# A change to a kernel

A Trainium2 kernel in raw Bass. Each change is traced through the code before it is run; then its result is given, and at the end why.

## The inputs

The reference program's inputs, by name, type and shape:

~~~text
x: float32 [128, 128, 128]
adj: float32 [128, 128, 128]
L0_gnn_Wq: float32 [128, 128]
L0_gnn_bq: float32 [128]
L0_gnn_Wk: float32 [128, 128]
L0_gnn_bk: float32 [128]
L0_gnn_Wv: float32 [128, 128]
L0_gnn_bv: float32 [128]
L0_gnn_Wo: float32 [128, 128]
L0_gnn_bo: float32 [128]
L0_ffn_Wr: float32 [128, 8]
L0_ffn_W1s: float32 [128, 512]
L0_ffn_b1s: float32 [512]
L0_ffn_W2s: float32 [512, 128]
L0_ffn_b2s: float32 [128]
L0_ffn_W1p: float32 [8, 128, 512]
L0_ffn_b1p: float32 [8, 512]
L0_ffn_W2p: float32 [8, 512, 128]
L0_ffn_b2p: float32 [8, 128]
~~~

## The kernel

This version passes the check below. Parts that the changes do not touch are left out, as marked.

~~~python
from contextlib import ExitStack
import concourse.bass as bass
from concourse import mybir
ALU = mybir.AluOpType
ACT = mybir.ActivationFunctionType
AX_X = mybir.AxisListType.X
F32 = mybir.dt.float32
U32 = mybir.dt.uint32
I32 = mybir.dt.int32
F16 = mybir.dt.float16
BF16 = mybir.dt.bfloat16
P = 128
NT = 128
GT = 4
NG = NT // GT
H = 8
HD = 16
VW = 2 * HD
HH = H // 2
NEG = -9000000000000000.0
EPS = 1e-5
E = 8
EA = E + 1
FC = 4
F = FC * P
TOP = 2
SHARED = E
UT = GT * P
WHOLE = TOP * NT * P // UT - E
HALF = UT // 2
NU = WHOLE + (TOP * NT * P - WHOLE * UT) // HALF + E
ROW = P + 2
REGION = NT * P + UT
assert REGION % P == 0 and (E - 1) * REGION // P + NT <= 2048
BLANK = E * REGION
SENT = NG - 3
KEPT = NG
SCALE_COLS = (NT + 1) * E
XS = 64.0
WS = 64.0
HS = 16.0
def attention_phase(nc, ctx, d, x_res, x_rows, row_words, logits, rt, row_sent, xT_dram, slots_dram):
    def sb(name, shape, dt=F32):
        return ctx.enter_context(nc.sbuf_tensor(name, shape, dt))
    def ps(name, shape, dt=F32):
        return ctx.enter_context(nc.psum_tensor(name, shape, dt))
    def sem(name):
        return ctx.enter_context(nc.semaphore(name))
    ident = sb("ident", [P, P])
    ident16 = sb("ident16", [P, P], F16)
    identb = sb("identb", [P, P], BF16)
    ones = sb("ones", [P, P])
    wq, wk, wv, wo = (sb(n, [P, P]) for n in ("wq", "wk", "wv", "wo"))
    wr = sb("wr", [P, E])
    wr64 = sb("wr64", [P, E])
    wr16 = sb("wr16", [P, 2, E], F16)
# ... lines 57 to 71 left out
    QT = sb("QT", [P, 2, GT * P])
    KT = sb("KT", [P, 2, 2, GT * P])
    V = sb("V", [P, 2, GT, H, VW])
# ... lines 75 to 94 left out
    S = ps("S", [P, 4, 512])
    PT = ps("PT", [P, HH, P])
    OD = ps("OD", [P, 512])
    ON = ps("ON", [P, 512])
    M0 = ps("M0", [P, 512])
    S_heads = S[:, :, 0:2 * P].rearrange("p r (e k) -> p r e k", e=2)
    RANK = ON[:, H * VW:H * VW + GT * E].rearrange("p (j e) -> p j e", e=E)
# ... lines 102 to 113 left out
    def wait(eng, name, count):
        if not (isinstance(count, int) and count <= 0):
            eng.wait_ge(s[name], count)
    def set_up(eng, g):
        if not isinstance(g, int):
            eng.wait_ge(prep, 4)
    LAST_ROWS = {NG - 2: xnT, NG - 1: QT[:, 1]}
    def rows16(g):
        if isinstance(g, int) and g in LAST_ROWS:
            return LAST_ROWS[g][:, :].bitcast(F16).rearrange("p (j a c) -> p j a c", j=GT, a=2)
        return x16[:]
    def has(g, off=0, n=NG):
        return not isinstance(g, int) or 0 <= g - off < n
    M0_ORDER = [("aT", 2, "aT_sb"), ("out", 2, "x2_done"), ("xT", -1, "xT_sb"),
                ("Q", -1, "q_sb"), ("K", -1, "k_sb"), ("V", -1, "v_sb"), ("lg", 3, "lg_sb")]
    LAST = {(NG - 2, "aT"): S[:, 0], (NG - 2, "out"): S[:, 1], (NG - 1, "aT"): S[:, 2], (NG - 1, "out"): S[:, 3]}
    def last_bank(g, task):
        return LAST.get((g, task), M0) if isinstance(g, int) else M0
    def m0_free(pe, task, g):
        at = [t[0] for t in M0_ORDER].index(task)
        while True:
            at -= 1
            if at < 0:
                at, g = len(M0_ORDER) - 1, g - 1
                if isinstance(g, int) and g < -1:
                    return
            _, off, emptied = M0_ORDER[at]
            if has(g, off):
                wait(pe, emptied, g - off + 1)
                return
# ... lines 144 to 147 left out
    def rows_turned(eng, g):
        if isinstance(g, int) and g in last_turned:
            eng.wait_ge(last_turned[g], GT * 16)
        else:
            wait(eng, "x2T_in", (g + 1) * GT * 16)
    NCONST = 13
# ... lines 154 to 157 left out
    def _(sp):
# ... lines 159 to 166 left out
        def load_x(g, q):
            if not isinstance(g, int) or g >= 2:
                sp.wait_ge(x_loaded[q], g // 2 * 16 if isinstance(g, int) else (g - q) * 8)
            sp.dma_start(x_res[:, bass.ds(g * GT, GT), :],
                         d["x"][bass.ds(g * GT, GT)].rearrange("b t c -> t b c")).then_inc(x_loaded[q], 16)
        def load_adj(g, q):
            wait(sp, "mask_ready", g - 1)
            sp.dma_start(adj[:, q], d["adj"][bass.ds(g * GT, GT)].rearrange("b t c -> t b c")).then_inc(adj_loaded[q], 16)
        def store_xT(g, q):
            rows_turned(sp, g)
            sp.dma_start(xT_dram[bass.ds(g, 1)].rearrange("o p a t -> p o a t"),
                         xT[:, q].unsqueeze(1)).then_inc(xT_stored[q], 16)
        def keep_rows(g):
            wait(sp, "split_done", g + 1)
            sp.dma_start(x_rows[:, bass.ds(g * GT, GT), 0:2 * P], rows16(g).rearrange("p j a c -> p j (a c)"))\
                .then_inc(s["rows_kept"], 16)
        def turn_rows(g, q):
            done = last_turned[g] if isinstance(g, int) and g in last_turned else s["x2T_in"]
            for j in range(GT):
                sp.dma_start_transpose(xT[:, q, :, j * P:(j + 1) * P], rows16(g)[:, j].rearrange("p a c -> p (a c)"))\
                    .then_inc(done, 16)
# ... lines 188 to 233 left out
    def pair_blocks(eng, step):
        step(-1, 1)
        step(0, 0)
        step(1, 1)
        step(2, 0)
        step(3, 1)
        with eng.Fori(2, NG // 2 - 1) as r:
            step(2 * r, 0)
            step(2 * r + 1, 1)
        step(NG - 2, 0)
        step(NG - 1, 1)
    @nc_block.gpsimd
    def _(pool):
# ... lines 247 to 253 left out
        def norm1(g, q):
# ... lines 255 to 261 left out
            pool.tensor_tensor(xn[:], xg, mv1[:, q, :, 0:1].to_broadcast([P, GT, P]),
                               ALU.subtract).then_inc(s["xc1_done"], 1)
            wait(pool, "rs1_done", g + 1)
            wait(pool, "xc1_done", g + 1)
# ... lines 266 to 273 left out
        def split(g):
# ... lines 275 to 279 left out
            pool.tensor_tensor(xc2[:], x_res[:, bass.ds(g * GT, GT), :], mv2[:, :, 0:1].to_broadcast([P, GT, P]),
                               ALU.subtract).then_inc(s["xc2_done"], 1)
            wait(pool, "rs2_done", g + 1)
            wait(pool, "xc2_done", g + 1)
# ... lines 284 to 296 left out
            wait(pool, "xs2_done", g + 1)
            pool.tensor_copy(rows[:, :, 0], xc2[:]).then_inc(s["hi_done"], 1)
            wait(pool, "hi_done", g + 1)
            pool.tensor_tensor(rows[:, :, 1], xc2[:], rows[:, :, 0], ALU.subtract).then_inc(s["split_done"], 1)
        def mask(g, q):
            pool.wait_ge(adj_loaded[q], (g // 2 + 1) * 16)
            wait(pool, "s_ps", (g - 1) * GT)
            pool.tensor_scalar(negmask[:, q], adj[:, q], 0.0, NEG, ALU.is_le, ALU.mult).then_inc(s["mask_ready"], 1)
        def scatter(g, j, paced=None):
            if paced is not None and paced < NT:
                wait(pool, "s_ps", paced + 1)
            wait(pool, "slot_ready", g + 1)
            wait(pool, "rows_kept", 16 * (g + 1))
            if g:
                pool.wait_ge(row_sent[j], 16 * g)
            pool.indirect_dma_start(slots_dram, bass.IndirectOffsetOnAxis(ap=rt.pair_slot[:, g * GT + j, 0:1], axis=0),
                                    row_words[:, g * GT + j, :], None).then_inc(row_sent[j], 16)
# ... lines 314 to 338 left out
    def _(dve):
# ... lines 340 to 347 left out
        dve.wait_ge(prep, 9)
        dve.tensor_tensor(wr16[:, 1], wr64[:], wr16[:, 0], ALU.subtract).then_inc(prep, 1)
        dve.wait_ge(ids_set, 1)
        dve.tensor_scalar(phase, distance, E - 1, None, ALU.bitwise_and).then_inc(scan_steps, 1)
# ... lines 352 to 363 left out
        def stats1(g, q):
            set_up(dve, g)
            dve.wait_ge(x_loaded[q], (g // 2 + 1) * 16 if isinstance(g, int) else (g - q) * 8 + 16)
            wait(dve, "xn_ready", g - 1)
            wait(dve, "aggr1", g)
            for j in range(GT):
                last = dve.bn_stats(bn1[:, j, :], x_res[:, g * GT + j, :])
            last.then_inc(s["bn1_done"], 1)
        def gather1(g, q):
            wait(dve, "bn1_done", g + 1)
            if not isinstance(g, int):
                dve.memset(turn[:], 0.0)
            for j in range(GT):
                last = dve.bn_aggr(mv1[:, q, j, :], bn1[:, j, :])
            last.then_inc(s["aggr1"], 1)
        def keep_K(g, q):
            wait(dve, "k_ps", g + 1)
            dve.tensor_scalar(KT[:, q, 0], M0[:, :], parity[:, 0:1], kb[:, 0:1], ALU.mult, ALU.add).then_inc(s["k_even"], 1)
        def residual(g, bank=M0):
            wait(dve, "out_ps", g + 1)
            wait(dve, "bias_added", g + 1)
            xg = x_res[:, bass.ds(g * GT, GT), :]
            dve.tensor_tensor(xg, bank[:, :].rearrange("p (j c) -> p j c", j=GT), xg, ALU.add).then_inc(s["x2_done"], 1)
        def stats2(g):
            set_up(dve, g)
            wait(dve, "x2_done", g + 1)
            wait(dve, "aggr2", g)
            for j in range(GT):
                last = dve.bn_stats(bn2[:, j, :], x_res[:, g * GT + j, :])
            last.then_inc(s["bn2_done"], 1)
        def gather2(g):
            set_up(dve, g)
            wait(dve, "bn2_done", g + 1)
            wait(dve, "xs2_done", g)
            for j in range(GT):
                last = dve.bn_aggr(mv2[:, j, :], bn2[:, j, :])
            last.then_inc(s["aggr2"], 1)
        def normalise(t, g, q, j):
            wait(dve, "on_ps", t + 1)
            wait(dve, "norm_done", t)
            dve.reciprocal(rden[:], ON_heads[:, :, HD]).then_inc(s["rec_done"], 1)
            wait(dve, "rec_done", t + 1)
            if j == 0:
                wait(dve, "aT_ps", g - 1)
            dve.tensor_tensor(attn[:, q, j], ON_heads[:, :, 0:HD], rden[:].unsqueeze(2).to_broadcast([P, H, HD]),
                              ALU.mult).then_inc(s["norm_done"], 1)
        def softmax_shift(t, b):
            wait(dve, "s_ps", t + 1)
            wait(dve, "sub_done", t)
            dve.tensor_reduce(smax[:].rearrange("p (r e) -> p r e", e=2), S_heads, AX_X, ALU.max).then_inc(s["max_done"], 1)
            wait(dve, "max_done", t + 1)
            wait(dve, "pt_ps", 2 * (t - 1))
            dve.tensor_tensor(probs[:, b].rearrange("p (r e) k -> p r e k", e=2), S_heads,
                              smax[:].rearrange("p (r e) -> p r e", e=2).unsqueeze(3).to_broadcast([P, 4, 2, P]),
                              ALU.subtract).then_inc(s["sub_done"], 1)
        def choose(g, q):
            set_up(dve, g)
# ... lines 421 to 439 left out
        def place(g, q, turned):
            wait(dve, "rank_ps", g + 1)
            wait(dve, "on_ps", turned)
            dve.tensor_tensor(eq[:], RANK, pick[:, q, 0:GT], ALU.mult).then_inc(s["slot_terms"], 1)
            with nc.allow_low_precision(reason="whole numbers up to 2048"):
                dve.tensor_reduce(count[:, 1 - q], pick[:, q].rearrange("p j e -> p e j"), AX_X, ALU.add).then_inc(s["counted"], 1)
            set_up(dve, g)
            wait(dve, "slot_terms", g + 1)
            with nc.allow_low_precision(reason="whole numbers below 2 ** 24"):
                dve.tensor_reduce(rt.pair_slot[:, bass.ds(g * GT, GT), 0], eq[:], AX_X, ALU.add).then_inc(s["slot_ready"], 1)
# ... lines 450 to 496 left out
    def _(act):
        act.wait_ge(prep, 8)
        def evac(task, g, q):
            if task == "xT":
                wait(act, "xT_ps", g + 1)
                act.activation(xnT[:], M0[:, :], ACT.Copy).then_inc(s["xT_sb"], 1)
            elif task == "Q":
                wait(act, "q_ps", g + 1)
                act.activation(QT[:, q], M0[:, :], ACT.Identity, bias=qb[:], scale=0.25).then_inc(s["q_sb"], 1)
            elif task == "K":
                wait(act, "k_ps", g + 1)
                wait(act, "k_even", g + 1)
                act.activation(KT[:, q, 1], M0[:, :], ACT.Identity, bias=kb[:, 1:2],
                               scale=parity[:, 1:2]).then_inc(s["k_sb"], 1)
            elif task == "V":
                wait(act, "v_ps", g + 1)
                act.activation(V[:, q, :, :, 0:HD].rearrange("p j h c -> p (j h) c"),
                               M0[:, :].rearrange("p (j c) -> p j c", c=HD), ACT.Copy).then_inc(s["v_sb"], 1)
            elif task == "aT":
                wait(act, "aT_ps", g + 1)
                act.activation(attnT[:], last_bank(g, task)[:, :], ACT.Copy).then_inc(s["aT_sb"], 1)
            elif task == "lg":
                set_up(act, g)
                wait(act, "lg_ps", g + 1)
                act.activation(logits[:, bass.ds(g * GT, GT), :], M0[:, 0:GT * E].rearrange("p (j e) -> p j e", e=E),
                               ACT.Copy, scale=1.0 / (XS * WS)).then_inc(s["lg_sb"], 1)
        def keep_transposed(t, half):
            wait(act, "pt_ps", 2 * t + half + 1)
            if half == 0:
                wait(act, "pv_ps", t - 1)
            return PT[:, :, :]
        def step(g, q):
            for j in range(GT):
# ... lines 530 to 534 left out
                if has(t, 1, NT):
                    act.activation(pT[:, (j - 1) % 2, 0:HH], keep_transposed(t - 1, 0), ACT.Copy).then_inc(s["pt_sb"], 1)
                if a and has(a[1]):
                    evac(*a)
                if has(t, 1, NT):
                    act.activation(pT[:, (j - 1) % 2, HH:H], keep_transposed(t - 1, 1), ACT.Copy).then_inc(s["pt_sb"], 1)
                if has(t, 0, NT):
                    wait(act, "sub_done", t + 1)
                    pr = probs[:, j % 2]
                    act.activation(pr, pr, ACT.Exp).then_inc(s["exp_done"], 1)
                if has(t, 2, NT):
                    wait(act, "pv_ps", t - 1)
                    act.activation(oT[:], OD[:, 0:2 * P].rearrange("p (a t) -> p a t", a=2), ACT.Copy).then_inc(s["o_sb"], 1)
        def drain():
            evac("lg", NG - 4, 0)
            act.activation(pT[:, 1, 0:HH], keep_transposed(NT - 1, 0), ACT.Copy).then_inc(s["pt_sb"], 1)
            evac("aT", NG - 2, 0)
            act.activation(pT[:, 1, HH:H], keep_transposed(NT - 1, 1), ACT.Copy).then_inc(s["pt_sb"], 1)
            for t in (NT - 2, NT - 1):
                wait(act, "pv_ps", t + 1)
                act.activation(oT[:], OD[:, 0:2 * P].rearrange("p (a t) -> p a t", a=2), ACT.Copy).then_inc(s["o_sb"], 1)
            evac("aT", NG - 1, 1)
            for g in range(NG - 3, NG):
                evac("lg", g, g % 2)
# ... lines 559 to 561 left out
    def _(pe):
# ... lines 563 to 565 left out
        def m0_task(task, g, q, step_g):
# ... lines 567 to 572 left out
            elif task in "QK":
                m0_free(pe, task, step_g)
                mm = pe.matmul(M0[:, :], (wq if task == "Q" else wk)[:], xnT[:], start=True, stop=True)
                mm.then_inc(s["q_ps" if task == "Q" else "k_ps"], 1)
            elif task == "V":
                m0_free(pe, task, step_g)
# ... lines 579 to 611 left out
        def rank(g, q, tiles):
            wait(pe, "pick_done", g + 1)
            wait(pe, "counted", g + 1)
            wait(pe, "norm_done", tiles)
            pe.matmul(RANK, rt.before[:], pick[:, q, 0:GT], start=True, stop=False)
            pe.matmul(RANK, rt.ones[:], pick[:, q, GT].unsqueeze(1).to_broadcast([P, GT, E]), start=False, stop=False)
            for j in range(GT - 1):
                mm = pe.matmul(RANK[:, j + 1:GT], rt.ones[:], pick[:, q, j].unsqueeze(1).to_broadcast([P, GT - 1 - j, E]),
                               start=False, stop=j == GT - 2)
            mm.then_inc(s["rank_ps"], 1)
# ... lines 622 to 677 left out
        def turn_probs(half):
            if half == 0:
                wait(pe, "exp_done", NT)
                wait(pe, "pt_sb", 2 * (NT - 1))
            else:
                wait(pe, "pt_sb", 2 * (NT - 1) + 1)
            for h in range(HH):
                mm = pe.transpose(PT[:, h], probs[:, 1, half * HH + h], ident[:])
            mm.then_inc(s["pt_ps"], 1)
        def turn_output(t):
            wait(pe, "o_sb", t + 1)
            wait(pe, "norm_done", t)
            for a in range(2):
                mm = pe.transpose(ON[:, a * P:(a + 1) * P], oT[:, a], ident[:])
            mm.then_inc(s["on_ps"], 1)
        def times_V(t):
            wait(pe, "pt_sb", 2 * (t + 1))
            wait(pe, "o_sb", t)
            for a in range(2):
                for r in range(HH):
                    mm = pe.matmul(OD[VW * r:VW * r + VW, a * P:(a + 1) * P], V[:, 1, t % GT, HH * a + r],
                                   pT[:, t % 2, HH * a + r], start=True, stop=True)
            mm.then_inc(s["pv_ps"], 1)
# ... lines 701 to 718 left out
def router_phase(nc, ctx, d, f, rt, logits, row_words, row_sent, xT_dram, slots_dram):
    def sb(name, shape, dt=F32):
        return ctx.enter_context(nc.sbuf_tensor(name, shape, dt))
    def sem(name):
        return ctx.enter_context(nc.semaphore(name))
    CH = 8
    CT = NT // CH
# ... lines 726 to 730 left out
    NB = EA * FC
    bias_rows = sb("bias_rows", [NB, P])
    R = f.Y[:, :].rearrange("p b j c -> p b (j c)")
# ... lines 734 to 747 left out
    def _(sp):
        sp.dma_start(f.hid[:, 0], d["W1s"]).then_inc(w_loaded[0], 16)
        sp.dma_start(f.hid[:, 1].rearrange("p (c d) -> p c d", c=FC),
                     d["W2s"].rearrange("(c p) d -> p c d", p=P)).then_inc(w_loaded[1], 16)
        sp.dma_start(f.ident[:], d["ident"]).then_inc(c_loaded, 16)
        sp.dma_start(bias_rows[0:E * FC], d["b1p"].rearrange("e (c p) -> (e c) p", p=P)).then_inc(c_loaded, 16)
        sp.dma_start(bias_rows[E * FC:EA * FC], d["b1s"].rearrange("(c p) -> c p", p=P)).then_inc(c_loaded, 16)
        sp.dma_start(f.b2s[:], d["b2s"].unsqueeze(0).to_broadcast([P, P])).then_inc(b2_loaded, 16)
        for u in range(2):
            sp.dma_start(f.xT[:, u].unsqueeze(1), xT_dram[u:u + 1].rearrange("o p a t -> p o a t"))\
                .then_inc(f.xT_ready[u], 16)
    @block.scalar
    def _(act):
        for n, parts in enumerate(shared_parts):
            st = f.hid[:, n]
            act.wait_ge(w_loaded[n], 16)
            act.activation(st, st, ACT.Copy, scale=WS).then_inc(w_scaled, 1)
            act.wait_ge(w_scaled, n + 1)
            act.activation(parts[0], st, ACT.Copy).then_inc(w_hi, 1)
        act.wait_ge(biases_ps, 1)
        act.activation(f.biases[:, :, :], f.B6[:, 0:NB].rearrange("p (e c) -> p e c", c=FC), ACT.Copy).then_inc(biases_sb, 1)
        act.wait_ge(diff_ready, 1)
        act.activation(rt.e2[:], diff[:], ACT.Exp).then_inc(exp2_ready, 1)
        act.wait_ge(exp2_ready, 1)
    @block.gpsimd
    def _(pool):
        for g in range(SENT, KEPT):
            if g == KEPT - 1:
                for n, parts in enumerate(shared_parts):
                    pool.wait_ge(w_hi, n + 1)
                    pool.tensor_tensor(parts[1], f.hid[:, n], parts[0], ALU.subtract).then_inc(w_lo, 1)
            for j in range(GT):
                pool.wait_ge(row_sent[j], 16 * g)
                pool.indirect_dma_start(slots_dram, bass.IndirectOffsetOnAxis(ap=rt.pair_slot[:, g * GT + j, 0:1], axis=0),
                                        row_words[:, g * GT + j, :], None).then_inc(row_sent[j], 16)
        for j in range(GT):
            pool.wait_ge(row_sent[j], 16 * KEPT)
        pool.tensor_copy(row_words[:, 0:KEPT * GT, P:P + 1], row_words[:, 0:KEPT * GT, P + 1:P + 2]).then_inc(second_ids, 1)
        pool.wait_ge(second_ids, 1)
        pool.wait_ge(w_lo, 2)
    @block.tensor
    def _(pe):
        pe.wait_ge(c_loaded, 16 * 3)
        pe.transpose(f.B6[:, 0:NB], bias_rows[:], f.ident[0:NB, 0:NB]).then_inc(biases_ps, 1)
        pe.wait_ge(biases_sb, 1)
        pe.wait_ge(pick2_ready, 1)
        for c in range(CH):
            mm = pe.matmul(chunk_counts[:, c:c + 1], pick2[:, c * CT:(c + 1) * CT, :].rearrange("p t e -> p (t e)"),
                           rt.ones[:, 0:1], start=True, stop=True)
        mm.then_inc(counts_ps, 1)
        for b in range(2):
            pe.matmul(R[:, b], rt.before[:], pick2[:, b * NT // 2:(b + 1) * NT // 2, :].rearrange("p t e -> p (t e)"),
                      start=True, stop=False)
            pe.matmul(R_tiles[:, b * NT // 2:(b + 1) * NT // 2], rt.ones[:], counts1.unsqueeze(1).to_broadcast([P, NT // 2, E]),
                      start=False, stop=False)
        pe.wait_ge(counts_sb, 1)
        for c in range(CH):
            for b in range(2):
                first, end = max(c * CT, b * NT // 2), (b + 1) * NT // 2
                if first < end:
                    pe.matmul(R_tiles[:, first:end], counts[:, c], rt.later[:, (first - c * CT) * E:(end - c * CT) * E],
                              start=False, stop=c == (CH if b else CH // 2) - 1)
        pe.matmul(totals, rt.ones[:], counts1, start=True, stop=False)
        for c in range(CH):
            mm = pe.matmul(totals, counts[:, c], rt.later[:, NT * E:(NT + 1) * E], start=False, stop=c == CH - 1)
        mm.then_inc(ranks_ps, 1)
    @block.vector
    def _(dve):
        steps = [0]
        def then(ins):
            steps[0] += 1
            ins.then_inc(routed, 1)
            dve.wait_ge(routed, steps[0])
        def wide(v):
            return v.unsqueeze(2).to_broadcast([P, NT, E])
        def over_tiles(v):
            return v.unsqueeze(1).to_broadcast([P, NT, E])
        keys = over_tiles(rt.keys[:])
        then(dve.tensor_reduce(m2[:], logits[:], AX_X, ALU.max))
        dve.tensor_tensor(diff[:], m2[:], rt.top1[:], ALU.subtract).then_inc(diff_ready, 1)
        then(dve.tensor_tensor(eq, logits[:], wide(m2[:]), ALU.is_equal))
        then(dve.tensor_tensor(eq, eq, keys, ALU.mult))
        then(dve.tensor_reduce(key[:], eq, AX_X, ALU.max))
        dve.tensor_tensor(pick2, wide(key[:]), keys, ALU.is_equal).then_inc(pick2_ready, 1)
        dve.wait_ge(counts_ps, 1)
        dve.tensor_copy(counts, chunk_counts.unsqueeze(2).to_broadcast([P, CH, P])).then_inc(counts_sb, 1)
        dve.wait_ge(ranks_ps, 1)
        then(dve.tensor_tensor(eq, R_tiles, pick2, ALU.mult))
        with nc.allow_low_precision(reason="whole numbers below 2 ** 24"):
            then(dve.tensor_reduce(rt.pair_slot[:, :, 1], eq, AX_X, ALU.add))
        then(dve.tensor_copy(rt.tot[:], totals))
        dve.wait_ge(b2_loaded, 16)
class Ffn:
    def __init__(self, nc, ctx, logits):
        def ps(name, shape, dt=F32):
            return ctx.enter_context(nc.psum_tensor(name, shape, dt))
        def sb(name, shape, dt=F32):
            return ctx.enter_context(nc.sbuf_tensor(name, shape, dt))
        self.w1 = sb("w1", [P, 2, EA, F], F16)
        self.w2 = sb("w2", [P, 2, EA, FC, P], F16)
        self.biases = sb("biases", [P, EA, FC])
        self.b2 = logits[:, :, :].rearrange("p t e -> p (t e)").rearrange("p (e c) -> p e c", c=P)
        self.b2s = sb("b2s_rows", [P, P])
        self.scaled_by_act = FC - 1
        self.hid = sb("hid", [P, FC, F])
        self.Z = ps("Z", [P, FC, UT])
        self.Y = ps("Y", [P, 2, GT, P])
        self.B6 = ps("B6", [P, 512])
        self.B7 = ps("B7", [P, 512])
        self.turn_pool = sb("turn_pool", [P, 2])
        self.h16 = sb("h16", [P, 2, 2, FC, F], F16)
        self.xT = sb("xTu", [P, 2, 2, UT], F16)
        self.ident = sb("ident_f", [P, P])
    def semaphores(self, nc, ctx, kind):
        def sem(name):
            return ctx.enter_context(nc.semaphore(f"{name}_{kind}"))
        self.xT_ready = [sem("xT_ready0"), sem("xT_ready1")]
        self.z_ps, self.gelu_done, self.hi_done, self.lo_done = sem("z_ps"), sem("gelu"), sem("hhi"), sem("hlo")
        self.y_ps, self.y_read, self.took_wait = sem("y_ps"), sem("y_read"), sem("took_wait")
        self.scaled = sem("scaled")
    def take_wait(self, pool, n):
        if not (isinstance(n, int) and n == 0):
            pool.wait_ge(self.took_wait, n)
        pool.tensor_tensor(self.turn_pool[:, 0:1], self.turn_pool[:, 1:2], self.turn_pool[:, 1:2],
                           ALU.add).then_inc(self.took_wait, 1)
    def bank(self, b, c):
        if b % 2 and c >= FC - 2:
            return (self.B6, self.B7)[c - (FC - 2)]
        return self.Z[:, c]
    def hidden(self, pe, u, e, b, w=UT):
        for c in range(FC):
            back = 2 if c >= FC - 2 else 1
            if not (isinstance(u, int) and u < back):
                pe.wait_ge(self.gelu_done, u * FC + (c + 1 - back * FC))
            for n, (k, m) in enumerate(((0, 0), (0, 1), (1, 0))):
                mm = pe.matmul(self.bank(b, c)[:, 0:w], self.w1[:, k, :, c * P:(c + 1) * P][:, e, :], self.xT[:, b, m, 0:w],
                               start=n == 0, stop=n == 2)
            mm.then_inc(self.z_ps, 1)
    def output(self, pe, u, e, b, w=UT):
        pe.wait_ge(self.lo_done, u * FC + FC)
        if not (isinstance(u, int) and u < 2):
            pe.wait_ge(self.y_read, u - 1)
        for j in range(w // P):
            for c in range(FC):
                for n, (k, m) in enumerate(((0, 0), (0, 1), (1, 0))):
                    mm = pe.matmul(self.Y[:, b, j], self.h16[:, b, k, c, j * P:(j + 1) * P], self.w2[:, m, :, c][:, e, :],
                                   start=c == 0 and n == 0, stop=c == FC - 1 and n == 2)
        mm.then_inc(self.y_ps, 1)
    def activate(self, act, u, bias, b, w=UT):
        def hi(c):
            act.wait_ge(self.gelu_done, u * FC + c + 1)
            if c == 0 and not (isinstance(u, int) and u < 2):
                act.wait_ge(self.y_ps, u - 1)
            act.activation(self.h16[:, b, 0, c, 0:w], self.hid[:, c, 0:w], ACT.Copy, scale=HS).then_inc(self.hi_done, 1)
        for c in range(FC):
            act.wait_ge(self.z_ps, u * FC + c + 1)
            if not (isinstance(u, int) and u == 0):
                act.wait_ge(self.lo_done, u * FC + (c + 1 - FC))
            if 0 < c <= self.scaled_by_act:
                hi(c - 1)
            act.activation(self.hid[:, c, 0:w], self.bank(b, c)[:, 0:w], ACT.Gelu, bias=bias[:, c:c + 1],
                           scale=1.0 / (XS * WS)).then_inc(self.gelu_done, 1)
        if self.scaled_by_act == FC:
            hi(FC - 1)
    def lows(self, dve, u, b, w=UT):
        for c in range(FC):
            if c < self.scaled_by_act:
                dve.wait_ge(self.hi_done, u * self.scaled_by_act + c + 1)
            else:
                dve.wait_ge(self.gelu_done, u * FC + c + 1)
                dve.tensor_scalar(self.h16[:, b, 0, c, 0:w], self.hid[:, c, 0:w], HS, None, ALU.mult).then_inc(self.scaled, 1)
                dve.wait_ge(self.scaled, u * (FC - self.scaled_by_act) + c - self.scaled_by_act + 1)
            dve.scalar_tensor_tensor(out=self.h16[:, b, 1, c, 0:w], in0=self.hid[:, c, 0:w], scalar=HS,
                                     in1=self.h16[:, b, 0, c, 0:w], op0=ALU.mult, op1=ALU.subtract).then_inc(self.lo_done, 1)
def shared_phase(nc, ctx, d, f, rt, x_res, pair_weight, x_rows, row_words, row_sent, xT_dram, slots_dram):
    def sb(name, shape, dt=F32):
        return ctx.enter_context(nc.sbuf_tensor(name, shape, dt))
    def sem(name):
        return ctx.enter_context(nc.semaphore(name))
    NW = TOP * E
    NS = 4
    spare = x_rows[:, :, :].rearrange("p t c -> p (t c)")
    stage = spare[:, 0:2 * NS * F].bitcast(F32).rearrange("p (n f) -> p n f", n=NS)
    passed, terms = (spare[0:1, 2 * NS * F + 2 * n * NU * E:2 * NS * F + 2 * (n + 1) * NU * E].bitcast(F32)
                     .rearrange("p (u e) -> p u e", e=E) for n in range(2))
    FREED = 7
    STAGE = 12
    blank = sb("blank", [P, ROW], U32)
    unit_ids = sb("unit_ids", [1, NU])
    den = sb("den", [P, NT])
    count = sb("count", [P, E])
    need = sb("need", [P, E])
# ... lines 940 to 956 left out
    U = NG
    w_src = [d["W1p"][e] for e in range(E)] + [d["W2p"][e].rearrange("(c p) d -> p c d", p=P) for e in range(E)]
    def w_parts(n):
        return [f.w1[:, k, n] if n < E else f.w2[:, k, n - E].rearrange("p c d -> p (c d)") for k in range(2)]
    def rows_gone(eng):
        for j in range(GT):
            eng.wait_ge(row_sent[j], 16 * (NG + FREED))
    @block.sync
    def _(sp):
        sp.dma_start(f.b2, d["b2p"].unsqueeze(0).to_broadcast([P, E, P])).then_inc(b2_in, 16)
        sp.dma_start(unit_ids[:], d["unit-ids"].unsqueeze(0)).then_inc(c_loaded, 16)
        sp.dma_start(blank[:, P:P + 1], d["no_pair"]).then_inc(c_loaded, 16)
        def stage_weight(n):
            if n >= NS:
                sp.wait_ge(w_split, n - NS + 1)
            st = stage[:, n % NS]
            sp.dma_start(st if n < E else st.rearrange("p (c d) -> p c d", c=FC), w_src[n]).then_inc(w_staged[n % NS], 16)
        def blank_rows(at):
            sp.dma_start(slots_dram[bass.ds(at, UT), :].rearrange("(p j) c -> p j c", p=P),
                         blank[:].unsqueeze(1).to_broadcast([P, GT, ROW])).then_inc(blanked, 16)
        staged = 0
        for u in range(2, U):
            sp.wait_ge(f.z_ps, u * FC - FC)
            sp.dma_start(f.xT[:, u % 2].unsqueeze(1), xT_dram[u:u + 1].rearrange("o p a t -> p o a t"))\
                .then_inc(f.xT_ready[u % 2], 16)
            if u == STAGE:
                rows_gone(sp)
            if u >= STAGE and staged < NW:
                stage_weight(staged)
                staged += 1
            if u == 8:
                sp.wait_ge(c_loaded, 32)
                sp.wait_ge(blank_ready, 1)
                blank_rows(BLANK)
                sp.wait_ge(tails_known, 1)
            if 8 <= u < 8 + E:
                blank_rows(sp.value_load(tail_at[0:1, u - 8:u - 7], min_val=0, max_val=BLANK))
        sp.wait_ge(blanked, 16 * (E + 1))
        sp.wait_ge(b2_added, 1)
    @block.gpsimd
    def _(pool):
        pool.memset(f.turn_pool[:], 0.0)
        pool.memset(blank[:, 0:P], 0)
        pool.memset(blank[:, P + 1:ROW], 0).then_inc(blank_ready, 1)
        def scatter(t, k):
            j = t % GT
            pool.wait_ge(row_sent[j], 16 * (k * NG + t // GT))
            pool.indirect_dma_start(slots_dram, bass.IndirectOffsetOnAxis(ap=rt.pair_slot[:, t, k:k + 1], axis=0),
                                    row_words[:, t, :], None).then_inc(row_sent[j], 16)
        for u in range(NG):
            pool.wait_ge(f.z_ps, u * FC + 1)
            for t in range(u * GT, (u + 1) * GT):
                scatter(t, 1)
        for j in range(GT):
            pool.wait_ge(row_sent[j], 16 * TOP * NG)
    @block.tensor
    def _(pe):
        def unit(u, b):
            pe.wait_ge(f.xT_ready[b], u * 8 + 16 if b == 0 else u * 8 + 8)
            f.hidden(pe, u, SHARED, b)
            if not (isinstance(u, int) and u < 1):
                f.output(pe, u - 1, SHARED, 1 - b)
        unit(0, 0)
        unit(1, 1)
        unit(2, 0)
        unit(3, 1)
        with pe.Fori(2, U // 2) as r:
            unit(2 * r, 0)
            unit(2 * r + 1, 1)
        f.output(pe, U - 1, SHARED, 1)
    @block.scalar
    def _(act):
        def unit(u, b):
            f.activate(act, u, f.biases[:, SHARED], b)
        unit(0, 0)
        unit(1, 1)
        with act.Fori(1, U // 2) as r:
            unit(2 * r, 0)
            unit(2 * r + 1, 1)
    @block.vector
    def _(dve):
        steps = [0]
        def then(ins):
            steps[0] += 1
            ins.then_inc(tables, 1)
            dve.wait_ge(tables, steps[0])
        def add(u, b):
            dve.wait_ge(f.y_ps, u + 1)
            xg = x_res[:, u * GT:(u + 1) * GT, :]
            dve.scalar_tensor_tensor(out=xg, in0=f.Y[:, b], scalar=1.0 / (HS * WS), in1=xg,
                                     op0=ALU.mult, op1=ALU.add).then_inc(f.y_read, 1)
        def weights_of_pairs():
            then(dve.tensor_scalar(den[:], rt.e2[:], 1.0, None, ALU.add))
            then(dve.reciprocal(pair_weight[:, :, 0], den[:]))
            then(dve.tensor_tensor(pair_weight[:, :, 1], rt.e2[:], pair_weight[:, :, 0], ALU.mult))
        def units_of_experts():
# ... lines 1053 to 1069 left out
            then(dve.tensor_copy(need[:], need_i[:]))
            then(dve.tensor_scalar(last[:, 0:1], need[:, 0:1], float(WHOLE), None, ALU.add))
            for e in range(1, E):
                then(dve.tensor_tensor(last[:, e:e + 1], last[:, e - 1:e], need[:, e:e + 1], ALU.add))
            then(dve.tensor_tensor(half_stride[:], whole[:, 1:E + 1], whole[:, 0:E], ALU.subtract))
            then(dve.tensor_scalar(half_stride[:], half_stride[:], float(UT), float(REGION), ALU.mult, ALU.add))
            then(dve.scalar_tensor_tensor(out=half_stride[:], in0=need[:], scalar=-float(HALF), in1=half_stride[:],
                                          op0=ALU.mult, op1=ALU.add))
            then(dve.tensor_scalar(first[:, 0:1], whole[:, 0:1], float(UT), -float(WHOLE * HALF), ALU.mult, ALU.add))
            dve.tensor_copy(tail_at[:], rt.tot[0:1]).then_inc(tails_known, 1)
        def table_of_units():
            dve.wait_ge(c_loaded, 32)
            for units, ends, strides in ((slice(0, WHOLE), upto, stride), (slice(WHOLE, NU), last, half_stride)):
                n = units.stop - units.start
                then(dve.tensor_tensor(passed[:, units], ends[0:1].unsqueeze(1).to_broadcast([1, n, E]),
# ... lines 1085 to 1090 left out
            then(dve.tensor_copy(rt.unit_expert[:], expert_f[:]))
            then(dve.tensor_scalar(start_f[:, WHOLE:NU], start_f[:, WHOLE:NU], first[0:1, 0:1], None, ALU.add))
            for units, rows in ((slice(0, WHOLE), UT), (slice(WHOLE, NU), HALF)):
                then(dve.scalar_tensor_tensor(out=start_f[:, units], in0=unit_ids[:, units], scalar=float(rows),
                                              in1=start_f[:, units], op0=ALU.mult, op1=ALU.add))
            then(dve.tensor_scalar(start_f[:], start_f[:], float(BLANK), None, ALU.min))
            then(dve.tensor_copy(rt.unit_start[:], start_f[:]))
        def split_weight(n):
            hi, lo = w_parts(n)
            dve.wait_ge(w_staged[n % NS], 16 * (n // NS + 1))
            dve.tensor_scalar(hi, stage[:, n % NS], WS, None, ALU.mult).then_inc(w_hi, 1)
            dve.wait_ge(w_hi, n + 1)
            dve.scalar_tensor_tensor(out=lo, in0=stage[:, n % NS], scalar=WS, in1=hi,
                                     op0=ALU.mult, op1=ALU.subtract).then_inc(w_split, 1)
        dve.wait_ge(b2_in, 16)
        dve.tensor_tensor(f.b2, f.b2, f.b2s[:].unsqueeze(1).to_broadcast([P, E, P]), ALU.add).then_inc(b2_added, 1)
        split = 0
        for u in range(U):
            f.lows(dve, u, u % 2)
            if u >= 1:
                add(u - 1, 1 - u % 2)
# ... lines 1112 to 1118 left out
            if u > STAGE and split < NW:
                split_weight(split)
                split += 1
        add(U - 1, 1)
def routed_phase(nc, ctx, d, f, x_rows, unit_expert, unit_start, slots_dram, pairs_dram):
    def sem(name):
        return ctx.enter_context(nc.semaphore(name))
    f.semaphores(nc, ctx, "r")
    spare = x_rows[:, :, :].rearrange("p t c -> p (t c)")
    NY = 2
    NIN = 8
    LEAD = 6
    f.xT = spare[:, 0:NIN * 2 * UT].rearrange("p (n a t) -> p n a t", n=NIN, a=2)
    at = NIN * 2 * UT
    y_sb = [spare[:, at + n * 2 * UT:at + (n + 1) * 2 * UT].bitcast(F32).rearrange("p (j c) -> p j c", c=P)
            for n in range(NY)]
    at += NY * 2 * UT
    pair_of = [spare[:, at + n * 2 * GT:at + (n + 1) * 2 * GT].bitcast(U32) for n in range(NIN)]
    f.scaled_by_act = FC - 2
    slot_halves = slots_dram.bitcast(F16)
    turned = [sem(f"rows_turned{n}") for n in range(NIN)]
    numbers_in = [sem(f"numbers_in{n}") for n in range(NIN)]
    sent = [sem(f"y_sent{n}") for n in range(NY)]
    block = ctx.enter_context(nc.Block())
    U = NU
    def octets(eng, unit):
        for u in range(NIN):
            unit(u, u, UT, UT)
        with eng.Fori(1, WHOLE // NIN) as r:
            for n in range(NIN):
                unit(NIN * r + n, n, UT, UT)
        for n in range(NIN):
            unit(WHOLE + n, n, HALF, HALF if n >= 1 else UT)
        with eng.Fori(WHOLE // NIN + 1, NU // NIN) as r:
            for n in range(NIN):
                unit(NIN * r + n, n, HALF, HALF)
    def turns(u, n, buffers):
        return (u - n) * (16 // buffers)
    def early(u, n=0):
        return isinstance(u, int) and u < n
    @block.sync
    def _(sp):
        def load(u, n, w, w1):
            if not early(u, LEAD):
                sp.wait_ge(f.y_read, u + 1 - LEAD)
            row = sp.value_load(unit_start[0:1, bass.ds(u, 1)], min_val=0, max_val=BLANK)
            sp.dma_start_transpose(f.xT[:, n, :, 0:w], slot_halves[bass.ds(row, w), 0:2 * P]).then_inc(turned[n], 16)
            sp.dma_start(pair_of[n][:, 0:w // P].unsqueeze(2), slots_dram[bass.ds(row, w), P:P + 1].rearrange("(j p) o -> p j o", p=P),
                         allow_slow_non_contiguous=True)\
                .then_inc(numbers_in[n], 16)
        octets(sp, load)
    @block.gpsimd
    def _(pool):
        def send(u, n, w, w1):
            pool.wait_ge(f.y_read, u + 1)
            pool.wait_ge(numbers_in[n], turns(u, n, NIN) + 16)
            f.take_wait(pool, u)
            for j in range(w // P):
                pool.indirect_dma_start(
                    pairs_dram,
                    bass.IndirectOffsetOnAxis(ap=pair_of[n][:, j:j + 1], axis=0),
                    y_sb[n % NY][:, j], None,
                    bounds_check=TOP * NT * P - 1, oob_is_err=False).then_inc(sent[n % NY], 16)
        octets(pool, send)
        for n in range(NY):
            pool.wait_ge(sent[n], 16 * (WHOLE * GT + (NU - WHOLE) * HALF // P) // NY)
    @block.tensor
    def _(pe):
        def expert(u):
            return pe.value_load(unit_expert[0:1, bass.ds(u, 1)], min_val=0, max_val=E - 1)
        def unit(u, n, w, w1):
            pe.wait_ge(turned[n], turns(u, n, NIN) + 16)
            f.hidden(pe, u, expert(u), n, w)
            if not early(u, 1):
                f.output(pe, u - 1, expert(u - 1), 1 - n % 2, w1)
        octets(pe, unit)
        f.output(pe, U - 1, expert(U - 1), 1, HALF)
    @block.scalar
    def _(act):
        def unit(u, n, w, w1):
            e = act.value_load(unit_expert[0:1, bass.ds(u, 1)], min_val=0, max_val=E - 1)
            f.activate(act, u, f.biases[:, e], n % 2, w)
        octets(act, unit)
    @block.vector
    def _(dve):
        def sends_before(u, n, w):
            if w == UT:
                return turns(u, n, NY) * GT
            return turns(WHOLE, 0, NY) * GT + (turns(u, n, NY) - turns(WHOLE, 0, NY)) * (HALF // P)
        def keep_y(u, n, w):
            e = dve.value_load(unit_expert[0:1, bass.ds(u, 1)], min_val=0, max_val=E - 1)
            dve.wait_ge(f.y_ps, u + 1)
            if not early(u, NY):
                dve.wait_ge(sent[n % NY], sends_before(u, n % NY, w))
            dve.scalar_tensor_tensor(out=y_sb[n % NY][:, 0:w // P], in0=f.Y[:, n % 2, 0:w // P], scalar=1.0 / (HS * WS),
                                     in1=f.b2[:, bass.ds(e, 1)].to_broadcast([P, w // P, P]),
                                     op0=ALU.mult, op1=ALU.add).then_inc(f.y_read, 1)
        def unit(u, n, w, w1):
            f.lows(dve, u, n % 2, w)
            if not early(u, 1):
                keep_y(u - 1, (n - 1) % NIN, w1)
        octets(dve, unit)
        keep_y(U - 1, NIN - 1, HALF)
def combine_phase(nc, ctx, x_res, pair_weight, pairs_dram, out):
    def sem(name):
        return ctx.enter_context(nc.semaphore(name))
    CT = 8
    NB = 3
    y = ctx.enter_context(nc.sbuf_tensor("y_pairs", [P, NB, TOP, CT, P], F32))
    loaded = [sem(f"pairs_in{n}") for n in range(NB)]
    first_added, both_added, stored = sem("first_added"), sem("both_added"), sem("stored")
    block = ctx.enter_context(nc.Block())
    steps = NT // CT
    pairs = pairs_dram[0:TOP * NT * P, :].rearrange("(k p t) c -> p k t c", k=TOP, p=P)
    @block.sync
    def _(sp):
        for i in range(steps):
            if i >= NB:
                sp.wait_ge(both_added, i - NB + 1)
            for k in range(TOP):
                sp.dma_start(y[:, i % NB, k], pairs[:, k, i * CT:(i + 1) * CT, :]).then_inc(loaded[i % NB], 16)
    @block.scalar
    def _(act):
        for i in range(steps):
            act.wait_ge(both_added, i + 1)
            act.dma_start(out[i * CT:(i + 1) * CT].rearrange("b t c -> t b c"),
                          x_res[:, i * CT:(i + 1) * CT, :]).then_inc(stored, 16)
        act.wait_ge(stored, 16 * steps)
    @block.vector
    def _(dve):
        for i in range(steps):
            dve.wait_ge(loaded[i % NB], 16 * TOP * (i // NB + 1))
            for k in range(TOP):
                if k:
                    dve.wait_ge(first_added, i + 1)
                for t in range(CT):
                    xt = x_res[:, i * CT + t, :]
                    ins = dve.scalar_tensor_tensor(out=xt, in0=y[:, i % NB, k, t],
                                                   scalar=pair_weight[:, i * CT + t, k:k + 1], in1=xt,
                                                   op0=ALU.mult, op1=ALU.add)
                ins.then_inc(both_added if k else first_added, 1)
class Routing:
    def __init__(self, nc, ctx):
        def sb(name, shape, dt=F32):
            return ctx.enter_context(nc.sbuf_tensor(name, shape, dt))
# ... lines 1264 to 1269 left out
        self.before = sb("before16", [P, P], F16)
# ... lines 1271 to 1275 left out
def build(nc, d, out):
    xT_dram = nc.dram_tensor("xT_dram", (NG, P, 2, UT), F16).ap()
    slots_dram = nc.dram_tensor("slots_dram", (BLANK + UT, ROW), U32).ap()
    pairs_dram = nc.dram_tensor("pairs_dram", (TOP * NT * P, P), F32).ap()
    with ExitStack() as whole:
        def sb(name, shape, dt=F32, ctx=whole):
            return ctx.enter_context(nc.sbuf_tensor(name, shape, dt))
        x_res = sb("x_res", [P, NT, P])
        pair_weight = sb("pair_weight", [P, NT, TOP])
        with ExitStack() as mid:
            logits = sb("logits", [P, NT, E], ctx=mid)
            rt = Routing(nc, mid)
            x_rows = sb("x_rows", [P, NT, 2 * ROW], F16, ctx=mid)
            row_words = x_rows[:, :, :].rearrange("p t c -> p (t c)").bitcast(U32).rearrange("p (t c) -> p t c", c=ROW)
            row_sent = [mid.enter_context(nc.semaphore(f"row_sent{i}")) for i in range(GT)]
# ... lines 1291 to 1302 left out
_INS = ["x", "adj"] + ["L0_gnn_" + n for n in ("Wq", "bq", "Wk", "bk", "Wv", "bv", "Wo", "bo")] + \
       ["L0_ffn_" + n for n in ("Wr", "W1s", "b1s", "W2s", "b2s", "W1p", "b1p", "W2p", "b2p")]
def kernel(**inputs):
# ... lines 1306 to 1322 left out
    for name, a in arrays.items():
        fed[f"in_{name}_dram"] = a
        d[name.split("_")[-1] if name in _INS else name] = nc.dram_tensor(
            f"in_{name}_dram", a.shape, _mybir.dt.from_np(a.dtype), kind="ExternalInput").ap()
    out = nc.dram_tensor("out_0_dram", (NT, P, P), _mybir.dt.float32, kind="ExternalOutput").ap()
# ... lines 1328 to 1331 left out
~~~

## The check

Each version is built for the chip and then run in the instruction-level simulator with its race detector on. The run must end, and the outputs must be finite and agree with the reference within bounds. A version can fail by a data race, a semaphore race, a deadlock, NaN or inf, wrong values, a read of memory that it has not written, or a refusal by the build. The simulator fills memory that was never written with NaN and refuses most reads of bytes that still belong to an earlier tile.

## Change 1, to the kernel above

~~~diff
--- before.py
+++ after.py
@@ -35,6 +35,7 @@
 BLANK = E * REGION
 SENT = NG - 3
 KEPT = NG
+LATE = 2
 SCALE_COLS = (NT + 1) * E
 XS = 64.0
 WS = 64.0
@@ -856,6 +857,7 @@
         self.B7 = ps("B7", [P, 512])
         self.turn_pool = sb("turn_pool", [P, 2])
         self.h16 = sb("h16", [P, 2, 2, FC, F], F16)
+        self.pieces = [self.h16[:, b] for b in range(2)]
         self.xT = sb("xTu", [P, 2, 2, UT], F16)
         self.ident = sb("ident_f", [P, P])
     def semaphores(self, nc, ctx, kind):
@@ -870,6 +872,8 @@
             pool.wait_ge(self.took_wait, n)
         pool.tensor_tensor(self.turn_pool[:, 0:1], self.turn_pool[:, 1:2], self.turn_pool[:, 1:2],
                            ALU.add).then_inc(self.took_wait, 1)
+    def piece(self, b):
+        return self.pieces[b % len(self.pieces)]
     def bank(self, b, c):
         if b % 2 and c >= FC - 2:
             return (self.B6, self.B7)[c - (FC - 2)]
@@ -890,15 +894,15 @@
         for j in range(w // P):
             for c in range(FC):
                 for n, (k, m) in enumerate(((0, 0), (0, 1), (1, 0))):
-                    mm = pe.matmul(self.Y[:, b, j], self.h16[:, b, k, c, j * P:(j + 1) * P], self.w2[:, m, :, c][:, e, :],
+                    mm = pe.matmul(self.Y[:, b % 2, j], self.piece(b)[:, k, c, j * P:(j + 1) * P], self.w2[:, m, :, c][:, e, :],
                                    start=c == 0 and n == 0, stop=c == FC - 1 and n == 2)
         mm.then_inc(self.y_ps, 1)
     def activate(self, act, u, bias, b, w=UT):
         def hi(c):
             act.wait_ge(self.gelu_done, u * FC + c + 1)
-            if c == 0 and not (isinstance(u, int) and u < 2):
-                act.wait_ge(self.y_ps, u - 1)
-            act.activation(self.h16[:, b, 0, c, 0:w], self.hid[:, c, 0:w], ACT.Copy, scale=HS).then_inc(self.hi_done, 1)
+            if c == 0 and not (isinstance(u, int) and u < len(self.pieces)):
+                act.wait_ge(self.y_ps, u + 1 - len(self.pieces))
+            act.activation(self.piece(b)[:, 0, c, 0:w], self.hid[:, c, 0:w], ACT.Copy, scale=HS).then_inc(self.hi_done, 1)
         for c in range(FC):
             act.wait_ge(self.z_ps, u * FC + c + 1)
             if not (isinstance(u, int) and u == 0):
@@ -915,10 +919,10 @@
                 dve.wait_ge(self.hi_done, u * self.scaled_by_act + c + 1)
             else:
                 dve.wait_ge(self.gelu_done, u * FC + c + 1)
-                dve.tensor_scalar(self.h16[:, b, 0, c, 0:w], self.hid[:, c, 0:w], HS, None, ALU.mult).then_inc(self.scaled, 1)
+                dve.tensor_scalar(self.piece(b)[:, 0, c, 0:w], self.hid[:, c, 0:w], HS, None, ALU.mult).then_inc(self.scaled, 1)
                 dve.wait_ge(self.scaled, u * (FC - self.scaled_by_act) + c - self.scaled_by_act + 1)
-            dve.scalar_tensor_tensor(out=self.h16[:, b, 1, c, 0:w], in0=self.hid[:, c, 0:w], scalar=HS,
-                                     in1=self.h16[:, b, 0, c, 0:w], op0=ALU.mult, op1=ALU.subtract).then_inc(self.lo_done, 1)
+            dve.scalar_tensor_tensor(out=self.piece(b)[:, 1, c, 0:w], in0=self.hid[:, c, 0:w], scalar=HS,
+                                     in1=self.piece(b)[:, 0, c, 0:w], op0=ALU.mult, op1=ALU.subtract).then_inc(self.lo_done, 1)
 def shared_phase(nc, ctx, d, f, rt, x_res, pair_weight, x_rows, row_words, row_sent, xT_dram, slots_dram):
     def sb(name, shape, dt=F32):
         return ctx.enter_context(nc.sbuf_tensor(name, shape, dt))
@@ -1134,6 +1138,9 @@
             for n in range(NY)]
     at += NY * 2 * UT
     pair_of = [spare[:, at + n * 2 * GT:at + (n + 1) * 2 * GT].bitcast(U32) for n in range(NIN)]
+    at += NIN * 2 * GT
+    f.pieces = f.pieces + [spare[:, at + n * 2 * FC * UT:at + (n + 1) * 2 * FC * UT].rearrange("p (k c t) -> p k c t", k=2, c=FC)
+                           for n in range(2)]
     f.scaled_by_act = FC - 2
     slot_halves = slots_dram.bitcast(F16)
     turned = [sem(f"rows_turned{n}") for n in range(NIN)]
@@ -1148,7 +1155,7 @@
             for n in range(NIN):
                 unit(NIN * r + n, n, UT, UT)
         for n in range(NIN):
-            unit(WHOLE + n, n, HALF, HALF if n >= 1 else UT)
+            unit(WHOLE + n, n, HALF, HALF if n >= LATE else UT)
         with eng.Fori(WHOLE // NIN + 1, NU // NIN) as r:
             for n in range(NIN):
                 unit(NIN * r + n, n, HALF, HALF)
@@ -1189,15 +1196,16 @@
         def unit(u, n, w, w1):
             pe.wait_ge(turned[n], turns(u, n, NIN) + 16)
             f.hidden(pe, u, expert(u), n, w)
-            if not early(u, 1):
-                f.output(pe, u - 1, expert(u - 1), 1 - n % 2, w1)
+            if not early(u, LATE):
+                f.output(pe, u - LATE, expert(u - LATE), (n - LATE) % NIN, w1)
         octets(pe, unit)
-        f.output(pe, U - 1, expert(U - 1), 1, HALF)
+        for u in range(U - LATE, U):
+            f.output(pe, u, expert(u), u % NIN, HALF)
     @block.scalar
     def _(act):
         def unit(u, n, w, w1):
             e = act.value_load(unit_expert[0:1, bass.ds(u, 1)], min_val=0, max_val=E - 1)
-            f.activate(act, u, f.biases[:, e], n % 2, w)
+            f.activate(act, u, f.biases[:, e], n, w)
         octets(act, unit)
     @block.vector
     def _(dve):
@@ -1214,11 +1222,12 @@
                                      in1=f.b2[:, bass.ds(e, 1)].to_broadcast([P, w // P, P]),
                                      op0=ALU.mult, op1=ALU.add).then_inc(f.y_read, 1)
         def unit(u, n, w, w1):
-            f.lows(dve, u, n % 2, w)
-            if not early(u, 1):
-                keep_y(u - 1, (n - 1) % NIN, w1)
+            f.lows(dve, u, n, w)
+            if not early(u, LATE):
+                keep_y(u - LATE, (n - LATE) % NIN, w1)
         octets(dve, unit)
-        keep_y(U - 1, NIN - 1, HALF)
+        for u in range(U - LATE, U):
+            keep_y(u, u % NIN, HALF)
 def combine_phase(nc, ctx, x_res, pair_weight, pairs_dram, out):
     def sem(name):
         return ctx.enter_context(nc.semaphore(name))
~~~

### Trace

**Step 1. The hunks.**
- Constants: `LATE = 2` is added.
- `Ffn.__init__`: `pieces` is a list of the two views `h16[:, b]`.
- `piece(b)` returns `pieces[b % len(pieces)]`.
- `output`: reads `piece(b)` and writes PSUM `Y[:, b % 2, j]`.
- `activate`/`hi`: the wait becomes `y_ps >= u + 1 - len(pieces)`, and the write goes to `piece(b)[:, 0, c]`.
- `lows`: reads and writes `piece(b)`.
- `routed_phase`: two more pieces are carved from `spare` (`x_rows`).
- `octets`: the transition octet uses `w1 = UT` for n = 0 and 1.
- PE: `output` lags by 2, with two outputs at the tail.
- ACT: passes `n` instead of `n % 2`.
- DVE: passes `n`, `keep_y` lags by 2, with two at the tail.

**Step 2. Constants.** `TOP*NT*P` is 32768, so WHOLE = 64 - 8 = 56, HALF = 256, and NU = 56 + 4096/256 + 8 = 80. `octets` runs units 0..7, then r = 1..6 (8..55), then 56..63, then r = 8, 9 (64..79). Since 8 is a multiple of 4 and of 2, `n % 4 == u % 4` and `n % 2 == u % 2`.

**Step 3. Do the carved pieces fit, and are they free?** `x_rows` holds 128*260 = 33280 halves per partition. `xT` takes 8*2*512 = 8192, `y_sb` 2048 (to 10240), `pair_of` 64 (to 10304), and the two pieces 4096 each (to 18496). No two views overlap. The earlier users are row sources, `stage`, `passed` and `terms`. Row sends end with pool's `row_sent[j], 16 * TOP * NG`. Staging DMAs are consumed by `split_weight` through `w_staged`: 16 weights are staged at u = 12..27 and split at u = 13..28, inside U = 32. The new block follows, so the region is free. Each half is written before it is read: hi by ACT (c = 0, 1) or DVE (c = 2, 3), lo by DVE, and only columns `0:w` are read. The operands are fp16 SBUF with the same `[k, c, t]` layout as `h16`, so the stationary slice remains [128, 128].

**Step 4. Does the shared phase change?** There `len(pieces)` is 2, so `u + 1 - 2` equals the old `u - 1`, the guard remains `u < 2`, and b is 0 or 1. The extension happens later, in `routed_phase`. The behaviour is the same.

**Step 5. Can `hi` overwrite a piece PE still reads?** Unit u reuses the piece of u - 4. `hi(0)` waits `y_ps >= u - 3`, and `mm.then_inc(self.y_ps, 1)` on output(u-4) brings the count to exactly u - 3. Matmuls complete in program order. For u = 4 it waits for 1, which output(0) in PE unit 2 gives; for u = 30 it waits for 27, given by output(26) in PE unit 28; for u = 79 it waits for 76, from output(75) in unit 77.

DVE's own hi writes (c = 2, 3; `scaled_by_act = 2`) have no `y_ps` wait. Are they unordered? DVE has first passed `hi_done >= 2u + 1` for c = 0, an increment made by `hi(0)` after ACT's wait. That orders DVE's lo and hi writes behind output(u-4).

**Step 6. Does PE read finished pieces?** `output(u-2)` waits `lo_done >= (u-2)*4 + 4`. DVE reaches each lo after `hi_done` or `scaled`, so both halves are complete. At u = 2 it reads piece 0 at 4; at the tail, outputs 78 and 79 read pieces 78%8%4 = 2 and 3. ACT wrote unit 78 with n = 6, piece 2, and unit 79 with n = 7, piece 3. The indices agree.

**Step 7. Is `hid` still protected?** gelu(u, c) waits `lo_done >= 4u + c - 3`, which is lo(u-1, c). That lo follows every reader of `hid[:, c]`, including `hi(c)` through `hi_done` and the DVE scaling through `scaled`. Lag in the output does not enter here.

**Step 8. Y banks.** output(v) writes Y[v%2] and waits `y_read >= v - 1`, so keep_y(v-2), the last reader of that bank, has completed. For v = 2, PE unit 4 needs keep_y(0) from DVE unit 2. `keep_y` uses `n % 2` with `(n - 2) % 8`, which has the same parity as v. Output(v+1) may run beside keep_y(v), but in the other bank. Z, B6 and B7 retain their `gelu_done` waits.

**Step 9. Does the extra lag make a cycle?** DVE unit u runs lows(u), then keep_y(u-2). The latter waits `y_ps >= u - 1`, from output(u-2), which PE issues after hidden(u). hidden(u) needs at most gelu(u-1), which needs lo(u-2) and `y_ps` u - 4 for its hi; those come from earlier PE units. lows(u) needs gelu(u), which needs hidden(u) and lo(u-1), plus output(u-4) for hi. Every edge points to earlier work.

Could SP close a loop? load(u) waits `y_read >= u - 5`, from keep_y(u-6) in DVE unit u - 4, which needs hidden(u-4) and so load(u-4). For u = 6 it waits for keep_y(0), in DVE unit 2. Here the lead of 6 exceeds the lag of 2, leaving four loaded units. keep_y(v) needs the sends of v - 2, which need only keep_y(v-2). There is no cycle.

**Step 10. Input buffers with the later y.** load(u) overwrites `xT[n]` and `pair_of[n]` of unit u - 8. keep_y(u-6) implies output(u-6), issued after hidden(u-4), so hidden(u-8) is over. It also passed the `sent` count covering unit u - 8, so that send's index reads are over. This also means `numbers_in[n]` and `turned[n]` gain no increment while an older wait on them is pending.

**Step 11. Widths at the transition.** Units 56 and 57 call with `w1 = UT` for outputs 54 and 55; unit 58 calls with HALF for output 56. In `sends_before`, u = 55 with UT gives 54*8*4 = 1728, matching 27 earlier odd units of 64. For u = 56 with HALF it gives 448*4 + 0 = 1792, which is 28*64. For u = 58 it gives 1792 + 16*2 = 1824, one half unit of 32 more. In the second loop r = 8, n = 0 gives unit 62 with n' = 6, again HALF. The counts are met exactly.

**Step 12. Count at the ends.** PE outputs run 0..77 within the units and 78, 79 after; `keep_y` does the same, so `y_ps` and `y_read` both reach 80 and pool's send(79) passes. `early(u, LATE)` skips u = 0 and 1 only. `expert(u - LATE)` inside a loop starts at index 6, never negative. Register loads per unit are the same in number.

**Step 13. Weighing.** `choose`, `build` and others are partly left out, but the pieces rest on printed lines. No fault was found. The riskiest new access is DVE's unguarded hi write into a reused piece, closed by `dve.wait_ge(self.hi_done, ...)` behind ACT's `act.wait_ge(self.y_ps, u + 1 - len(self.pieces))`. The forecast is a pass.

Verdict before the run: it passes the check (chance of passing: 93 in 100).

### Result

The version passed the check. It also gave the right result on a Trainium2 chip.

## Why change 1 passed

A near version failed with a data race:

~~~text
RaceCondition: Single-core race (core 0)
WRITE(x_rows) without proper synchronization with prior op WRITE(x_rows) that updates numbers_in2 to 16, but this WRITE only waited on numbers_in2 >= 0. The prior op is SDMA packets on HWDGE queue of SP (qSPDynamicHW) engines 0,1,2,3,4,5,6,7,8,9,10,11,12,13,14,15 (#340 on engine 0).
[cut]
~~~

From that version to this one:

~~~diff
--- before.py
+++ after.py
@@ -1139,4 +1139,5 @@
     at += NY * 2 * UT
     pair_of = [spare[:, at + n * 2 * GT:at + (n + 1) * 2 * GT].bitcast(U32) for n in range(NIN)]
+    at += NIN * 2 * GT
     f.pieces = f.pieces + [spare[:, at + n * 2 * FC * UT:at + (n + 1) * 2 * FC * UT].rearrange("p (k c t) -> p k c t", k=2, c=FC)
                            for n in range(2)]
~~~

The easiest place to break was the carve of two new pieces out of `spare`. `pair_of` covers halves 10240 to 10304 of each partition. `at += NIN * 2 * GT` moves `at` past those 64 halves, so the pieces run from 10304 to 18496, inside the 33280 of `x_rows`.

The near version lacks that line. Its first new piece starts at 10240, and its k = 0, c = 0 block of 512 halves covers all eight `pair_of` buffers. Piece 2 is first used by unit 2, whose `hi(0)` on ACT writes columns `0:w`. The message reports a WRITE to `x_rows` against the SP DMA that raises `numbers_in2` to 16, with a wait of only `numbers_in2 >= 0`. The DMA is likely the load of `pair_of[2]` and the write likely that ACT copy; the message does not name the second instruction. ACT's chain reaches PE's wait on `turned[n]`; only the Pool's `send` waits on `numbers_in[n]`.

The rule comes from the code and the Trainium skill's DMA page: a DMA's landing is known from its own full semaphore count, not from an earlier DMA of the same queue. Reuse of the pieces is separately held by `act.wait_ge(self.y_ps, u + 1 - len(self.pieces))`.

The trace in hindsight. The forecast was right. Step 3 decided it: `pair_of` ends at 10304, the pieces at 18496, and "No two views overlap" recounts correctly; the near version breaks exactly that. Steps 5, 8 and 11 also recount: `hi(0)` waits for u - 3, output(v) for v - 1, and the send counts are 1728, 1792 and 1824. One clause of step 9 is too strong: the sends of v - 2 do not need only keep_y(v-2), since `send` also waits on `numbers_in[n]` and, in `take_wait`, on `took_wait`; both come from earlier work, so there is still no cycle. Step 13 named the DVE hi write as riskiest, while the near run shows the carve offset was the place that broke. The doubts left in step 13 about `choose` and `build` carried no weight; the run agrees, and the chip run gave the right result too.

To carry over. When a change carves another view from a shared scratch buffer by a running offset, add up each earlier view's end and check that the offset was advanced past the last one; an overlap with a DMA target has to be ordered against that DMA, and here ACT's chain at unit 2 did not wait on its semaphore.
